# A change to a kernel

A Trainium2 kernel in raw Bass. Each change is traced through the code before it is run; then its result is given, and at the end why.

## The inputs

The reference program's inputs, by name, type and shape:

~~~text
x: float32 [4, 256, 256]
ctx_768: float32 [4, 4096, 192]
L0_xattn_Wq: float32 [256, 1024]
L0_xattn_Wk: float32 [192, 1024]
L0_xattn_Wv: float32 [192, 1024]
L0_xattn_Wo: float32 [1024, 256]
L0_xattn_bo: float32 [256]
L0_attn_q_w: float32 [256, 256]
L0_attn_k_w: float32 [256, 256]
L0_attn_v_w: float32 [256, 256]
L0_attn_Wq: float32 [16, 16, 16]
L0_attn_Wk: float32 [16, 16, 16]
L0_attn_g_w: float32 [256, 256]
L0_attn_g_b: float32 [256]
L0_attn_base_decay_logits: float32 [16, 16]
L0_attn_out_w: float32 [256, 256]
L0_attn_out_b: float32 [256]
L0_attn_ln_g: float32 [256]
L0_attn_ln_b: float32 [256]
L0_ffn_gate_w: float32 [8, 256]
L0_ffn_w1: float32 [8, 256, 256]
L0_ffn_b1: float32 [8, 256]
L0_ffn_w2: float32 [8, 256, 256]
L0_ffn_b2: float32 [8, 256]
L0_ffn_w3: float32 [8, 256, 256]
L0_ffn_b3: float32 [8, 256]
L0_ffn_sw1: float32 [512, 256]
L0_ffn_sw2: float32 [512, 256]
L0_ffn_sw3: float32 [256, 512]
~~~

## The kernel

This version passes the check below. Parts that the changes do not touch are left out, as marked.

~~~python
import concourse.bass as bass
from concourse import mybir
from contextlib import ExitStack
F32 = mybir.dt.float32
F32R = mybir.dt.float32r
ALU = mybir.AluOpType
ACT = mybir.ActivationFunctionType
AX = mybir.AxisListType
P = 128
DM = 256
ROWS = 256
RT = ROWS // P
KEYS = 4096
CTX = 192
HEADS = 16
DH = 64
CH = 512
NC = KEYS // CH
KT = CH // P
QH = 4
NG = HEADS // QH
EPS = 1e-5
MROW = 64
M2 = 96
def cross_attention(nc, nb, top, d):
    ctx = ExitStack()
    with ctx:
        def sb(name, shape, dt=F32):
            return ctx.enter_context(nc.sbuf_tensor(name, shape, dt))
        def sem(name):
            return ctx.enter_context(nc.semaphore(name))
        x1, ident, ones = top["x1"], top["ident"], top["ones"]
        NR = nb * RT
        C = sb("C", [P, 3, KEYS], F32R)
        craw = sb("craw", [P, 2, CH])
        KH = sb("KH", [P, 2, NC, CH], F32R)
        KL = sb("KL", [P, 2, NC, CH], F32R)
        V = sb("V", [P, NC * KT, QH * DH])
        PR = sb("PR", [P, 2, KT * ROWS])
        acc = sb("acc", [P, 2, KT * ROWS])
        wk = sb("wk", [P, 2, 4, P], F32R)
        wv = sb("wv", [P, 4, QH * DH], F32R)
        wq = sb("wq", [P, 2, 2, P])
        wo = sb("wo", [P, 2, 2, DM])
        Q1 = sb("Q1", [P, 2, 2, ROWS], F32R)
        Q2 = sb("Q2", [P, 2, 2, ROWS], F32R)
        qs = sb("qs", [P, ROWS])
        qh = sb("qh", [P, ROWS], F32R)
        amx = sb("amx", [P, 2, RT, NC])
        nmx = sb("nmx", [P, 2, RT])
        accf = sb("accf", [P, 2, ROWS])
        Ot = sb("Ot", [P, 2, ROWS])
        rl = sb("rl", [P, 2 * RT])
        zero = sb("zero", [P, 1])
        warm = sb("warm", [P, 1])
        xnT = sb("xnT_sb", [P, 2, ROWS])
        bo = sb("bo_sb", [P, DM])
        st6, mv, rs = sb("st6", [P, NR, 6]), sb("mv", [P, NR, 2]), sb("rs", [P, NR])
        flat = lambda t: t.rearrange("p a n -> p (a n)")
        xin = flat(PR[:, :, :]).rearrange("p (r n) -> p r n", n=DM)[:, 0:NR, :]
# ... lines 61 to 68 stand in the diff
        psS, psK, psA, psO, psV, psM = ps[:, 0:2, :], ps[:, 2, :], ps[:, 3:5, :], ps[:, 5, :], ps[:, 6, :], ps[:, 7, :]
        x_in, c_in = sem("x_in"), sem("c_in")
        wkraw_in, wvraw_in, wk_st, wv_st = sem("wkraw_in"), sem("wvraw_in"), sem("wk_st"), sem("wv_st")
        whi, wlo, xst, xn_in = sem("whi"), sem("wlo"), sem("xst"), sem("xn_in")
        init, filled = sem("init"), sem("filled")
        craw_in = [sem(f"craw_in{i}") for i in range(BUFS)]
        chi, cready = sem("chi"), sem("cready")
        wk_in = [sem(f"wk_in{i}") for i in range(2)]
        wq_in = [sem(f"wq_in{i}") for i in range(2)]
        wo_in = [sem(f"wo_in{i}") for i in range(2)]
        wv_in = sem("wv_in")
        k_ps, k_hi, k_lo = sem("k_ps"), sem("k_hi"), sem("k_lo")
        a_ps, a_max = sem("a_ps"), sem("a_max")
        s_ps, p_ready, pv_done = sem("s_ps"), sem("p_ready"), sem("pv_done")
        acc_done, fold_done = sem("acc_done"), sem("fold_done")
        o_sb = sem("o_sb")
        l_ps, rl_ready, out_ps, x_added = sem("l_ps"), sem("rl_ready"), sem("out_ps"), sem("x_added")
        q_ps, q_sb, q_hi, q_ready = sem("q_ps"), sem("q_sb"), sem("q_hi"), sem("q_ready")
        m_ready, m_ps, m_row = sem("m_ready"), sem("m_ps"), sem("m_row")
        v_ps, v_sb = sem("v_ps"), sem("v_sb")
        ln = norm_sems(sem, "n1")
        HS = 2 * 2 * NC
        V_JOB = {}
        for u in range(2 * NC):
            t = 18 + 9 * u // 5
# ... lines 94 to 103 stand in the diff
            def load_ctx(b, c, buf):
                sp.dma_start(crawb[buf], d["ctx"][bass.ds(b, 1), c].rearrange("o p t n -> p (o t) n")).then_inc(craw_in[buf], 16)
            def load_wk(p, slot):
                sp.dma_start(wk[:, slot, :, :].bitcast(F32), d["wk_split"][bass.ds(p, 1)].rearrange("o p t m -> p (o t) m")).then_inc(wk_in[slot], 16)
            def load_wq(p, slot):
                sp.dma_start(wq[:, slot, :, :], d["wq"][bass.ds(p, 1)].rearrange("o p t m -> p (o t) m")).then_inc(wq_in[slot], 16)
            def load_wo(p, slot):
                sp.dma_start(wo[:, slot, :, :], d["wo"][bass.ds(p, 1)].rearrange("o p h m -> p (o h) m")).then_inc(wo_in[slot], 16)
            def load_wv(g):
                sp.dma_start(wv[:].bitcast(F32), d["wv_split"][bass.ds(g, 1)].rearrange("o p t m -> p (o t) m")).then_inc(wv_in, 16)
            def load_xnT(b):
                sp.dma_start(xnT[:], d["xnT"][bass.ds(b, 1)].rearrange("o p t n -> p (o t) n")).then_inc(xn_in, 16)
            sp.dma_start(xin, d["x"]).then_inc(x_in, 16)
            sp.dma_start(rawk, d["wk"]).then_inc(wkraw_in, 16)
            load_ctx(0, 0, 0)
            sp.dma_start(ident[:], d["ident"]).then_inc(c_in, 16)
            sp.dma_start(rawv, d["wv"]).then_inc(wvraw_in, 16)
            load_ctx(0, 1, 1)
            load_ctx(0, 2, 2)
# ... lines 123 to 170 stand in the diff
            bank = lambda r: ps[:, r % 4, :]
            pe.wait_ge(c_in, 32)
            transpose_rows(pe, ln, NR, lambda r: x1[:, RT + r, :], bank, ident)
            pe.wait_ge(ln["t_sb"], NR)
            def split_product(out, stationary, moving):
                for i, (w, c) in enumerate([(0, 0), (0, 1), (2, 0), (1, 2), (3, 2)]):
                    mm = pe.matmul(out, stationary(w, c), moving(w, c), start=(i == 0), stop=(i == 4))
                return mm
            def project_q(slot):
                for t in range(2):
                    mm = pe.matmul(psM[:, 0:ROWS], wq[:, slot, t, :], xnT[:, t, :], start=(t == 0), stop=(t == 1))
                mm.then_inc(q_ps, 1)
            def project_k(slot, c):
                split_product(psK, lambda w, _: wk[:, slot, w, :], lambda _, k: C[:, k, c * CH:c * CH + CH]).then_inc(k_ps, 1)
            def guess(slot, h, c, before):
                for t in range(RT):
                    if before is not None:
                        pe.wait_ge(a_max, before + t - 1)
                    pe.matmul(psA[:, t, :], Q1[:, slot, h, t * P:t * P + P], KH[:, h, c, :],
                              start=True, stop=True).then_inc(a_ps, 1)
            def project_v(u):
                for k in range(2):
                    t = 2 * u + k
                    mm = split_product(psV[:, k * 256:k * 256 + 256], lambda _, c: C[:, c, t * P:t * P + P],
                                       lambda w, _: wv[:, w, :])
                mm.then_inc(v_ps, 1)
            def scores_part(part, slot, h, c, k, start=True):
                out = psS[:, k // 2, (k % 2) * ROWS:(k % 2) * ROWS + ROWS]
                if part == 0:
                    return pe.matmul(out, KH[:, h, c, k * P:k * P + P], Q1[:, slot, h, :], start=start, stop=False, skip_group_check=True)
                return pe.matmul(out, KL[0:M2, h, c, k * P:k * P + P], Q2[0:M2, slot, h, :], start=False, stop=True, skip_group_check=True)
            def scores(slot, h, c):
                for k in range(KT):
                    scores_part(0, slot, h, c, k)
                    mm = scores_part(1, slot, h, c, k)
                mm.then_inc(s_ps, 1)
            def scores_without_max(slot, h):
                for k in range(KT):
                    scores_part(0, slot, h, 0, k, start=(k % 2 == 0))
            def scores_with_max(slot, h):
                for k in range(KT):
                    mm = scores_part(1, slot, h, 0, k)
                mm.then_inc(s_ps, 1)
            def weighted_sum(hd, h, c):
                for k in range(KT):
                    half = k % 2
                    mm = pe.matmul(psO[half * DH:half * DH + DH, h * ROWS:h * ROWS + ROWS], V[:, c * KT + k, hd * DH:hd * DH + DH],
                                   PR[:, h, k * ROWS:k * ROWS + ROWS],
                                   start=(c == 0 and k < 2 and h == 0), stop=(c == NC - 1 and k >= 2), skip_group_check=True)
                mm.then_inc(pv_done, 1)
            def row_sums():
                for h in range(2):
                    for t in range(RT):
                        mm = pe.matmul(psM[:, 2 * h + t:2 * h + t + 1], accf[:, h, t * P:t * P + P], ones[:, 0:1], start=True, stop=True)
                mm.then_inc(l_ps, 1)
            def project_out(slot, h):
                for t in range(RT):
                    mm = pe.matmul(psM[:, t * DM:t * DM + DM], Ot[:, h, t * P:t * P + P], wo[:, slot, h, :], start=True, stop=True)
                mm.then_inc(out_ps, 1)
            def max_row(h):
                for t in range(RT):
                    mm = pe.matmul(psM[MROW:MROW + 1, ROWS + t * P:ROWS + t * P + P], nmx[:, h, t:t + 1], ident[:, :],
                                   start=True, stop=True)
                mm.then_inc(m_ps, 1)
# ... lines 235 to 260 stand in the diff
            pe.sem_inc(m_ps, 1)
# ... lines 262 to 274 stand in the diff
                        if t > 0 and pi == 0:
                            pe.wait_ge(v_sb, it * 16 + 2 * (u % (2 * NC) // 2) + 2)
                        if t % (2 * NC) == 1:
                            pe.wait_ge(o_sb, p + 1)
# ... lines 279 to 285 stand in the diff
                        project_k(nslot, c)
                    def next_guess(slot, k, n, c):
                        pe.wait_ge(k_hi, 4 * n + k + 3)
                        guess(slot, k, c, 4 * n + 2 * k)
# ... lines 290 to 318 stand in the diff
                        scores_without_max(pi, 1)
                        pe.wait_ge(m_row, 2 * p + 2)
                        scores_with_max(pi, 1)
                        sum_before()
                    else:
# ... lines 324 to 330 stand in the diff
                            sum_before()
                            next_guess(nslot, 1, nchunk - 1, c - 1)
# ... lines 333 to 339 stand in the diff
                        row_sums()
                    if c in (3, 4) and h == 0:
                        pe.wait_ge(rl_ready, p + 1)
                        pe.wait_ge(x_added, 4 * p + 2 * (c - 3) + 4)
                        pe.wait_ge(wo_in[nslot], (it + 1) * 16)
                        project_out(nslot, c - 3)
            loops(pe, quad)
            pairs = nb * HEADS // 2
# ... lines 348 to 354 stand in the diff
            pe.wait_ge(o_sb, pairs + 1)
            for h in range(2):
                pe.wait_ge(x_added, 4 * pairs + 2 * h + 4)
                project_out(1, h)
        @block.scalar
# ... lines 360 to 366 stand in the diff
            def keys_hi(c, h):
                own = slice(h * DH, h * DH + DH)
                act.activation(KH[own, h, c, :], psK[own], ACT.Copy).then_inc(k_hi, 1)
            def keys_hi_twice(c, before):
                for h in range(2):
                    own, other = slice(h * DH, h * DH + DH), slice((1 - h) * DH, (1 - h) * DH + DH)
                    act.wait_ge(k_hi, before + h + 1)
                    act.activation(KH[other, h, c, :], KH[own, h, c, :].bitcast(F32), ACT.Copy).then_inc(k_hi, 1)
            def scale_q():
                act.activation(qs[:], psM[:, 0:ROWS], ACT.Copy, scale=float(DH) ** -0.5).then_inc(q_sb, 1)
            def copy_max(slot, h):
                act.activation(Q2[MROW:MROW + 1, slot, h, :], psM[MROW:MROW + 1, ROWS:2 * ROWS], ACT.Copy).then_inc(m_row, 1)
            def first_context_hi(c):
                act.wait_ge(craw_in[c % BUFS], 16 * (c // BUFS) + 16)
# ... lines 381 to 420 stand in the diff
                    act.wait_ge(pv_done, T + 1)
                    act.wait_ge(acc_done, T + 1)
                    act.activation(PR[:, h, :], flat(psS), ACT.Exp).then_inc(p_ready, 1)
# ... lines 424 to 430 stand in the diff
                        keys_hi(c, 1)
                        keys_hi_twice(c, 4 * nchunk)
                    if last and 4 <= t < 4 + 2 * NC and h == 0:
                        k = (t - 4) // 2
                        act.wait_ge(craw_in[0], 16 * -(-NC // BUFS) + (b * NC + k + 1) * 16)
                        act.wait_ge(k_ps, NC * (it * 2 + 1) + k + 1)
                        context_hi(k, 0)
            loops(act, quad)
            pairs = nb * HEADS // 2
            act.wait_ge(pv_done, pairs * 2 * NC + 2)
            act.wait_ge(out_ps, 2 * pairs + 1)
            act.activation(flat(Ot[:, :, :]), psO, ACT.Copy).then_inc(o_sb, 1)
        @block.vector
        def _(dve):
            def context_lo(c, buf):
                k = slice(c * CH, c * CH + CH)
                dve.tensor_tensor(C[:, 1, k], crawb[buf][:, 0, :], C[:, 0, k].bitcast(F32), ALU.subtract)
                dve.tensor_tensor(C[DH:, 2, k], crawb[buf][DH:, 1, :], C[DH:, 2, k].bitcast(F32), ALU.subtract).then_inc(cready, 1)
            def keys_lo(c, h):
                dve.tensor_tensor(KL[0:DH, h, c, :], psK[h * DH:h * DH + DH], KH[h * DH:h * DH + DH, h, c, :].bitcast(F32), ALU.subtract).then_inc(k_lo, 1)
            def chunk_max(h, c, t):
                dve.tensor_reduce(amx[:, h, t, c:c + 1], psA[:, t, :], AX.X, ALU.max).then_inc(a_max, 1)
            def negate_max(h):
                dve.tensor_reduce(nmx[:, h, :], amx[:, h, :, :], AX.X, ALU.max, negate=True).then_inc(m_ready, 1)
            def copy_v(u):
                dve.tensor_copy(flat(V[:, 2 * u:2 * u + 2, :]), psV).then_inc(v_sb, 1)
            def split_q(slot, before):
                dve.tensor_copy(qh[:], qs[:]).then_inc(q_hi, 1)
                dve.wait_ge(q_hi, before + 1)
                for h in range(2):
                    own = slice(h * DH, h * DH + DH)
                    dve.tensor_copy(Q1[0:DH, slot, h, :], qh[own, :].bitcast(F32))
                    dve.tensor_copy(Q2[0:DH, slot, h, :], qh[own, :].bitcast(F32))
                    ins = dve.tensor_tensor(Q1[DH:, slot, h, :], qs[own, :], qh[own, :].bitcast(F32), ALU.subtract)
                ins.then_inc(q_ready, 1)
# ... lines 466 to 478 stand in the diff
            split_q(0, 0)
# ... lines 480 to 507 stand in the diff
                                dve.wait_ge(m_ready, 2 * p + 2)
                            for r in range(RT):
                                dve.wait_ge(a_ps, 4 * n + 2 * k + r + 1)
                                chunk_max(k, (c - 1) % NC, r)
                            if c == 0:
                                dve.wait_ge(a_max, 4 * n + 2 * k + 2)
                                dve.wait_ge(m_ps, 2 * p + 1)
                                negate_max(k)
                                if k == 0:
# ... lines 517 to 523 stand in the diff
                        if c < NC - 1:
# ... lines 525 to 531 stand in the diff
                    if c == 2 and h == 0:
                        dve.wait_ge(l_ps, p + 1)
                        dve.wait_ge(x_added, 4 * p + 4)
                        dve.reciprocal(rl[:, :], psM[:, 0:2 * RT]).then_inc(rl_ready, 1)
                    if c in (3, 4) and h == 0:
                        k = c - 3
                        dve.wait_ge(rl_ready, p + 1)
                        dve.wait_ge(out_ps, 2 * p + k + 2)
                        dve.wait_ge(x_added, 4 * p + 2 * k + 4)
                        add_rows((p + NC - 1) // NC, k)
                    if last and 4 <= t < 4 + 2 * NC and h == 0:
                        k = (t - 4) // 2
                        dve.wait_ge(chi, b * NC + NC + k + 1)
                        context_lo(k, 0)
            def add_rows(slot, h):
                for t in range(RT):
                    row = x1[:, bass.ds(slot * RT + t, 1), :].rearrange("p o n -> p (o n)")
                    dve.scalar_tensor_tensor(out=row, in0=psM[:, t * DM:t * DM + DM], scalar=rl[:, 2 * h + t:2 * h + t + 1], in1=row,
                                             op0=ALU.mult, op1=ALU.add).then_inc(x_added, 1)
            dve.wait_ge(filled, 6)
            dve.sem_inc(x_added, 4)
            loops(dve, quad)
            pairs = nb * HEADS // 2
            dve.wait_ge(l_ps, pairs + 1)
            dve.wait_ge(x_added, 4 * pairs + 4)
            dve.reciprocal(rl[:, :], psM[:, 0:2 * RT]).then_inc(rl_ready, 1)
            dve.wait_ge(rl_ready, pairs + 1)
            for h in range(2):
                dve.wait_ge(out_ps, 2 * pairs + h + 2)
                dve.wait_ge(x_added, 4 * pairs + 2 * h + 4)
                add_rows(nb, h)
            dve.wait_ge(x_added, 4 * pairs + 8)
        @block.gpsimd
        def _(pool):
            pool.memset(ones[:], 1.0)
            pool.memset(zero[:], 0.0)
            pool.memset(accf[:, :, :], 1.0)
            pool.memset(x1[:, 0:RT, :], 0.0).then_inc(filled, 1)
            pool.wait_ge(filled, 1)
# ... lines 571 to 577 stand in the diff
            pool.wait_ge(filled, 4)
            pool.wait_ge(init, 1)
            pool.memset(PR[:, 1, :], 0.0).then_inc(filled, 1)
            pool.wait_ge(xst, 16 * nb)
            pool.wait_ge(xn_in, 16)
            pool.memset(V[:, 28:32, :], 0.0).then_inc(filled, 1)
            pool.wait_ge(cready, NC)
# ... lines 585 to 591 stand in the diff
                    pool.wait_ge(p_ready, T + 2)
                    if c == 0:
                        pool.wait_ge(fold_done, 4 * p + 2 * h + 2)
                        pool.tensor_tensor(acc[:, h, :], PR[:, h, :], zero[:, 0:1].to_broadcast([P, KT * ROWS]), ALU.add).then_inc(acc_done, 1)
                    else:
                        pool.wait_ge(acc_done, T + 1)
                        pool.tensor_tensor(acc[:, h, :], acc[:, h, :], PR[:, h, :], ALU.add).then_inc(acc_done, 1)
                    if c == NC - 1:
                        pool.wait_ge(acc_done, T + 3)
                        pool.tensor_tensor(acc[:, h, 0:512], acc[:, h, 0:512], acc[:, h, 512:1024], ALU.add).then_inc(fold_done, 1)
                        pool.wait_ge(fold_done, 4 * p + 2 * h + 5)
                        pool.wait_ge(l_ps, p + 1)
                        pool.tensor_tensor(accf[:, h, :], acc[:, h, 0:256], acc[:, h, 256:512], ALU.add).then_inc(fold_done, 1)
            loops(pool, quad)
def norm_sems(sem, name):
    return {k: sem(f"{name}_{k}") for k in ("stats", "mean", "var", "sqrt", "rstd", "normed", "t_ps", "t_sb")}
def norm_vector(dve, s, tiles, src, dst, st6, mv, rs, ready=None):
    for r in range(tiles):
        if ready:
            ready(r)
        dve.bn_stats(st6[:, r, :], src(r)).then_inc(s["stats"], 1)
    for r in range(tiles):
        dve.wait_ge(s["stats"], r + 1)
        dve.bn_aggr(mv[:, r, :], st6[:, r, :]).then_inc(s["mean"], 1)
    dve.wait_ge(s["mean"], tiles)
    dve.tensor_scalar(rs[:], mv[:, :, 1], EPS, None, ALU.add).then_inc(s["var"], 1)
    dve.wait_ge(s["sqrt"], 1)
    dve.reciprocal(rs[:], rs[:]).then_inc(s["rstd"], 1)
    dve.wait_ge(s["rstd"], 1)
    for r in range(tiles):
        dve.tensor_scalar(dst(r), src(r), mv[:, r, 0:1], rs[:, r:r + 1], ALU.subtract, ALU.mult).then_inc(s["normed"], 1)
def norm_sqrt(act, s, rs):
    act.wait_ge(s["var"], 1)
    act.activation(rs[:], rs[:], ACT.Sqrt).then_inc(s["sqrt"], 1)
def transpose_rows(pe, s, tiles, src, bank, ident):
    for r in range(tiles):
        pe.wait_ge(s["normed"], r + 1)
# ... lines 629 to 633 left out
def copy_rows(act, s, tiles, bank, dst):
    for r in range(tiles):
        act.wait_ge(s["t_ps"], r + 1)
        act.activation(dst[:, :, r * P:r * P + P], bank(r)[:, 0:2 * P].rearrange("p (t n) -> p t n", t=2), ACT.Copy).then_inc(s["t_sb"], 1)
def recurrence(nc, nb, top, d):
    x1, ident = top["x1"], top["ident"]
    NR = nb * RT
    N = nb * ROWS
    HALVES = max(1, N // 512)
    W = N // HALVES
    G = 2
    ctx = ExitStack()
    with ctx:
# ... lines 647 to 686 left out
        v_ps, kv_ready, m_done, qm_ready, y_ps, y_sb = (sem(x) for x in ("vb_ps", "kv_ready", "m_done", "qm_ready", "y_ps", "y_sb"))
        o_ps, h_ready, scaled, fin = sem("o_ps"), sem("h_ready"), sem("scaled"), sem("fin2")
        ub = sem("ub")
        pairs = [(g, hf) for g in range(G) for hf in range(HALVES)]
        NJ = len(pairs)
# ... lines 692 to 705 left out
        bank = lambda r: ps[:, 4 + r % 4, :]
        @block.tensor
        def _(pe):
# ... lines 709 to 716 left out
            for n, (g, hf) in enumerate(pairs):
# ... lines 718 to 737 left out
            def broadcast_v(j, g, dd):
# ... lines 739 to 742 left out
                mm.then_inc(v_ps, 1)
# ... lines 744 to 769 left out
        def _(act):
# ... lines 771 to 775 left out
            act.activation(selvr[:, :, :], selv[:, :, :], ACT.Copy).then_inc(selr, 1)
            for n, (g, hf) in enumerate(pairs):
# ... lines 778 to 782 left out
                act.activation(vh[:, g, cols(hf)], ps[:, 4, 0:W], ACT.Copy).then_inc(vhi, 1)
                act.wait_ge(r_ps, 2 * n + 1)
                act.activation(qr[:, g, cols(hf)], ps[:, 6, 0:W], ACT.Copy).then_inc(qr_ready, 1)
            for g in range(G):
                act.wait_ge(y_ps, 16 * g + 16)
                act.activation(yT[:, g, :].rearrange("p (a n) -> p a n", a=HALVES), ps[:, 4 + 2 * g:4 + 2 * g + HALVES, 0:W], ACT.Copy).then_inc(y_sb, 1)
            norm_sqrt(act, lo, rsc)
        @block.vector
        def _(dve):
# ... lines 792 to 796 left out
            for n, (g, hf) in enumerate(pairs):
# ... lines 798 to 804 left out
                dve.tensor_tensor(vl[:, g, cols(hf)], ps[:, 4, 0:W], vh[:, g, cols(hf)].bitcast(F32), ALU.subtract).then_inc(vlo, 1)
# ... lines 806 to 811 left out
            for j in range(32):
# ... lines 813 to 815 left out
                dve.wait_ge(v_ps, j + 1)
# ... lines 817 to 849 left out
def experts(nc, nb, top, d, out):
    x2, ident = top["x1"], top["ident"]
    NR = nb * RT
    N = nb * ROWS
    HALVES = max(1, N // 512)
# ... lines 855 to 857 left out
    with ctx:
# ... lines 859 to 897 left out
        bank = lambda r: ps[:, 4 + r % 4, :]
# ... lines 899 to 903 left out
        def _(sp):
# ... lines 905 to 919 left out
            with sp.Fori(0, E // 2 - 1) as i:
# ... lines 921 to 929 left out
        def _(pe):
# ... lines 931 to 973 left out
            with pe.Fori(0, E // 2) as i:
# ... lines 975 to 986 left out
        def _(act):
# ... lines 988 to 999 left out
            for r in range(NR):
                act.wait_ge(wm_ps, r + 1)
                act.activation(wmT[:, r * P:r * P + P], ps[0:2 * E, 6 + r % 2, 0:P], ACT.Copy).then_inc(wm_sb, 1)
# ... lines 1003 to 1009 left out
            with act.Fori(0, E // 2) as i:
# ... lines 1011 to 1013 left out
        def _(dve):
# ... lines 1015 to 1024 left out
            link(dve.tensor_tensor(lg[:, :, :], logits, rows(mx), ALU.subtract))
# ... lines 1026 to 1073 left out
            with dve.Fori(0, E // 2) as i:
# ... lines 1075 to 1082 left out
        def _(pool):
            pool.wait_ge(t1_ready, 1)
            pool.sem_inc(y_ready, NJ)
            with pool.Fori(0, E) as e:
# ... lines 1087 to 1090 left out
def build(nc, nb, d, x1_out):
    top_ctx = ExitStack()
    with top_ctx:
        def sb(name, shape, dt=F32):
            return top_ctx.enter_context(nc.sbuf_tensor(name, shape, dt))
        x1 = sb("x1", [P, (nb + 1) * RT, DM])
        top = dict(x1=x1, ident=sb("ident_sb", [P, P]), ones=sb("ones_sb", [P, 1]))
        cross_attention(nc, nb, top, d)
        recurrence(nc, nb, top, d)
        experts(nc, nb, top, d, x1_out)
NB = 4
SCRATCH = {"xnT": (NB, P, 2, ROWS), "wk_split": (HEADS // 2, P, 4, P), "wv_split": (NG, P, 4, QH * DH), "wm_rows": (16, NB * ROWS)}
def layout(I, nb):
# ... lines 1104 to 1107 left out
    x, ctx = I["x"][:nb], I["ctx_768"][:nb]
    A["x"] = x.reshape(nb * RT, P, DM).transpose(1, 0, 2)
    t = ctx.transpose(0, 2, 1)
    c = np.stack([t[:, :P], np.concatenate([t[:, P:], t[:, P:]], 1)], 2)
    A["ctx"] = c.reshape(nb, P, 2, NC, CH).transpose(0, 3, 1, 2, 4)
    rows = lambda W: np.stack([W[:P], np.concatenate([W[P:], W[P:]], 0)], 1)
    A["wk"] = rows(I["L0_xattn_Wk"]).reshape(P, 2048)
    A["wv"] = rows(I["L0_xattn_Wv"]).reshape(P, 2048)
    A["wq"] = I["L0_xattn_Wq"].reshape(2, P, HEADS // 2, P).transpose(2, 1, 0, 3)
    wo = I["L0_xattn_Wo"].reshape(HEADS // 2, 2, 1, DH, DM)
    A["wo"] = rep(wo, (HEADS // 2, 2, 2, DH, DM)).reshape(HEADS // 2, 2, P, DM).transpose(0, 2, 1, 3)
# ... lines 1119 to 1165 left out
~~~

## The check

Each version is built for the chip and then run in the instruction-level simulator with its race detector on. The run must end, and the outputs must be finite and agree with the reference within bounds. A version can fail by a data race, a semaphore race, a deadlock, NaN or inf, wrong values, a read of memory that it has not written, or a refusal by the build. The simulator fills memory that was never written with NaN and refuses most reads of bytes that still belong to an earlier tile.

## Change 1, to the kernel above

~~~diff
--- before.py
+++ after.py
@@ -61,8 +61,8 @@
         raw = flat(V[:, :, :])
         rawk, rawv = raw[:, 0:2048], raw[:, 2048:4096]
         xnT_all = raw[:, 6144:6144 + 2 * nb * ROWS].rearrange("p (t n) -> p t n", t=2)
-        khf = KH[:, :, :, :].rearrange("p h c n -> p (h c n)")
-        klf = KL[:, :, :, :].rearrange("p h c n -> p (h c n)")
+        kh = KH[:, :, NC // 2:, :].rearrange("p s c n -> p s (c n)")
+        kl = KL[:, :, NC // 2:, :].rearrange("p s c n -> p s (c n)")
         crawb = [craw[:, :, :]] + [acc[:, h, :].rearrange("p (a n) -> p a n", a=2) for h in range(2)]
         BUFS = len(crawb)
         ps = ctx.enter_context(nc.psum_tensor("ps1", [P, 8, 512], F32))
@@ -94,10 +94,14 @@
             V_JOB[t % HS] = (u, t < HS)
         V_FIRST = sum(late for _, late in V_JOB.values())
         def loops(eng, quad):
-            with eng.Fori(0, nb) as b:
-                with eng.Fori(0, NG - 1) as g:
-                    quad(b * NG + g, b, g, False)
-                quad(b * NG + (NG - 1), b, NG - 1, True)
+            if nb > 1:
+                with eng.Fori(0, nb - 1) as b:
+                    with eng.Fori(0, NG - 1) as g:
+                        quad(b * NG + g, b, g, False, False)
+                    quad(b * NG + (NG - 1), b, NG - 1, True, False)
+            with eng.Fori(0, NG - 1) as g:
+                quad(g + (nb - 1) * NG, nb - 1, g, False, False)
+            quad(nb * NG - 1, nb - 1, NG - 1, False, True)
         block = ctx.enter_context(nc.Block())
         @block.sync
         def _(sp):
@@ -123,48 +127,57 @@
             sp.dma_start(bo[:], d["bo"]).then_inc(c_in, 16)
             for p in range(2):
                 load_wq(p, p)
-            kh = khf[:, 0:4096].bitcast(F32).rearrange("p (t h m) -> p t h m", t=4, h=HEADS // 2)
-            kl = klf[:, 0:4096].bitcast(F32).rearrange("p (t g m) -> p t g m", t=4, g=NG)
+            wks = kh.bitcast(F32).rearrange("p s (t h m) -> p s t h m", t=2, h=HEADS // 2)
+            wvs = kl.bitcast(F32).rearrange("p s (t g m) -> p s t g m", t=2, g=NG)
             sp.wait_ge(wlo, 1)
             for p in range(2):
-                sp.dma_start(wk[:, p, :, :].bitcast(F32), kh[:, :, p, :]).then_inc(wk_in[p], 16)
+                for k in range(2):
+                    sp.dma_start(wk[:, p, 2 * k:2 * k + 2, :].bitcast(F32), wks[:, k, :, p, :]).then_inc(wk_in[p], 16)
             for t in range(4):
-                sp.dma_start(d["wk_split"][:, :, t, :].rearrange("h p m -> p h m"), kh[:, t, :, :]).then_inc(wk_st, 16)
+                sp.dma_start(d["wk_split"][:, :, t, :].rearrange("h p m -> p h m"), wks[:, t // 2, t % 2, :, :]).then_inc(wk_st, 16)
+            def load_first_ctx(c):
+                sp.wait_ge(cready, c - BUFS + 1)
+                load_ctx(0, c, c % BUFS)
+            load_first_ctx(BUFS)
             sp.wait_ge(ln["t_sb"], NR)
             sp.dma_start(xnT[:], xnT_all[:, :, 0:ROWS]).then_inc(xn_in, 16)
             sp.wait_ge(wlo, 2)
-            sp.dma_start(wv[:].bitcast(F32), kl[:, :, 0, :]).then_inc(wv_in, 16)
+            for k in range(2):
+                sp.dma_start(wv[:, 2 * k:2 * k + 2, :].bitcast(F32), wvs[:, k, :, 0, :]).then_inc(wv_in, 16)
+            load_first_ctx(BUFS + 1)
+            load_first_ctx(BUFS + 2)
             for t in range(4):
-                sp.dma_start(d["wv_split"][:, :, t, :].rearrange("g p m -> p g m"), kl[:, t, :, :]).then_inc(wv_st, 16)
+                sp.dma_start(d["wv_split"][:, :, t, :].rearrange("g p m -> p g m"), wvs[:, t // 2, t % 2, :, :]).then_inc(wv_st, 16)
             for b in range(nb):
                 sp.dma_start(d["xnT"][b], xnT_all[:, :, b * ROWS:b * ROWS + ROWS]).then_inc(xst, 16)
             load_wo(NC - 1, 1)
             load_wo(0, 0)
-            for c in range(BUFS, NC):
-                sp.wait_ge(cready, c - BUFS + 1)
-                load_ctx(0, c, c % BUFS)
+            for c in range(BUFS + 3, NC):
+                load_first_ctx(c)
             sp.wait_ge(wk_st, 64)
             sp.wait_ge(wv_st, 64)
             sp.wait_ge(xst, 16 * nb)
-            def quad(it, b, g, last):
+            def quad(it, b, g, last, final):
                 for pi in range(2):
                     p = it * 2 + pi
                     of_next = lambda k: (g * 2 + pi + k) % (HEADS // 2)
-                    sp.wait_ge(k_ps, NC * p + NC)
-                    load_wk(of_next(2), pi)
-                    sp.wait_ge(q_ps, p + 1)
-                    load_wq(of_next(2), pi)
-                    if pi == 1:
+                    if not final:
+                        sp.wait_ge(k_ps, NC * p + NC)
+                        load_wk(of_next(2), pi)
+                        sp.wait_ge(q_ps, p + 1)
+                        load_wq(of_next(2), pi)
+                    if pi == 1 and not final:
                         sp.wait_ge(v_ps, it * 16 + 16)
                         load_wv((g + 1) % NG)
                     if last and pi == 0:
                         sp.wait_ge(q_ps, p + 2)
-                        load_xnT((b + 1) % nb)
+                        load_xnT(b + 1)
                         for c in range(NC):
                             sp.wait_ge(cready, b * NC + NC + c)
-                            load_ctx((b + 1) % nb, c, 0)
-                    sp.wait_ge(out_ps, 2 * p + 3)
-                    load_wo(of_next(1), (pi + 1) % 2)
+                            load_ctx(b + 1, c, 0)
+                    if not (final and pi == 1):
+                        sp.wait_ge(out_ps, 2 * p + 3)
+                        load_wo(of_next(1), (pi + 1) % 2)
             loops(sp, quad)
         @block.tensor
         def _(pe):
@@ -235,26 +248,28 @@
             pe.wait_ge(xn_in, 16)
             pe.wait_ge(wq_in[0], 16)
             project_q(0)
-            pe.wait_ge(wk_in[0], 16)
+            pe.wait_ge(wk_in[0], 32)
             for c in range(NC):
                 pe.wait_ge(cready, c + 1)
                 if c > 0:
                     pe.wait_ge(k_lo, 2 * c)
                     pe.wait_ge(k_hi, 4 * c)
                 project_k(0, c)
-                for u in range(2 * c, min(2 * c + 2, V_FIRST)):
-                    if u == 0:
-                        pe.wait_ge(wv_in, 16)
-                        pe.wait_ge(wlo, 2)
-                    else:
-                        pe.wait_ge(v_sb, u)
-                    project_v(u)
                 if c > 0:
                     if c == 1:
                         pe.wait_ge(q_ready, 1)
-                    for h in range(2):
-                        pe.wait_ge(k_hi, 4 * (c - 1) + h + 3)
-                        guess(0, h, c - 1, 4 * (c - 1) + 2 * h if 2 * (c - 1) + h > 0 else None)
+                    pe.wait_ge(k_hi, 4 * (c - 1) + 3)
+                    guess(0, 0, c - 1, 4 * (c - 1) if c > 1 else None)
+                if c < V_FIRST:
+                    if c == 0:
+                        pe.wait_ge(wv_in, 32)
+                        pe.wait_ge(wlo, 2)
+                    else:
+                        pe.wait_ge(v_sb, c)
+                    project_v(c)
+                if c > 0:
+                    pe.wait_ge(k_hi, 4 * (c - 1) + 4)
+                    guess(0, 1, c - 1, 4 * (c - 1) + 2)
             pe.wait_ge(filled, 6)
             pe.sem_inc(pv_done, 1)
             pe.sem_inc(out_ps, 1)
@@ -262,13 +277,14 @@
             for half in range(2):
                 pe.matmul(psO[half * DH:half * DH + DH, :], V[:, 31, DH:2 * DH], PR[:, 1, 0:2 * ROWS],
                           start=True, stop=False, skip_group_check=True)
-            def quad(it, b, g, last):
+            def quad(it, b, g, last, final):
                 for t in range(HS):
                     pi, c, h = t // (2 * NC), t % (2 * NC) // 2, t % 2
                     p, T = it * 2 + pi, it * HS + t
                     nslot = (pi + 1) % 2
                     chunk = NC * p + c
                     nchunk = chunk + NC
+                    more = not (final and pi == 1)
                     def sum_before():
                         pe.wait_ge(p_ready, T + 1)
                         u = (t - 1) % HS
@@ -279,7 +295,7 @@
                         weighted_sum(u // (2 * NC) * 2 + u % 2, u % 2, u % (2 * NC) // 2)
                     def next_keys():
                         if c == 0:
-                            pe.wait_ge(wk_in[nslot], (it + 1 + pi) * 16)
+                            pe.wait_ge(wk_in[nslot], (it + 2 + pi) * 16)
                         if last and pi == 1:
                             pe.wait_ge(cready, b * NC + NC + c + 1)
                         pe.wait_ge(k_lo, 2 * nchunk)
@@ -290,29 +306,33 @@
                     def v_job():
                         u, ahead = V_JOB[t]
                         if u == 0:
-                            pe.wait_ge(wv_in, (it + 1) * 16 + 16)
+                            pe.wait_ge(wv_in, (it + 3) * 16)
                         pe.wait_ge(v_sb, (it + ahead) * 16 + u)
                         project_v(u)
+                    v_now = t in V_JOB and not (final and V_JOB[t][1])
                     if c == 0 and h == 0:
-                        pe.wait_ge(wq_in[nslot], (it + 1 + pi) * 16)
-                        if last and pi == 1:
-                            pe.wait_ge(xn_in, (b + 2) * 16)
                         pe.wait_ge(x_added, 4 * p + 4)
-                        project_q(nslot)
+                        if more:
+                            pe.wait_ge(wq_in[nslot], (it + 1 + pi) * 16)
+                            if last and pi == 1:
+                                pe.wait_ge(xn_in, (b + 2) * 16)
+                            project_q(nslot)
                         next_guess(pi, 0, nchunk - 1, NC - 1)
                         sum_before()
                         next_guess(pi, 1, nchunk - 1, NC - 1)
                         pe.wait_ge(p_ready, T + 1)
                         scores_without_max(pi, 0)
                         pe.wait_ge(m_ready, 2 * p + 1)
-                        pe.wait_ge(q_sb, p + 2)
+                        if more:
+                            pe.wait_ge(q_sb, p + 2)
                         max_row(0)
-                        if t in V_JOB:
+                        if v_now:
                             v_job()
                         pe.wait_ge(m_row, 2 * p + 1)
                         scores_with_max(pi, 0)
                     elif c == 0:
-                        next_keys()
+                        if more:
+                            next_keys()
                         pe.wait_ge(m_ready, 2 * p + 2)
                         max_row(1)
                         pe.wait_ge(p_ready, T + 1)
@@ -324,7 +344,9 @@
                         pe.wait_ge(k_lo, 2 * chunk + h + 1)
                         pe.wait_ge(p_ready, T + 1)
                         scores(pi, h, c)
-                        if h == 0:
+                        if not more:
+                            sum_before()
+                        elif h == 0:
                             if c == 1:
                                 pe.wait_ge(q_ready, p + 2)
                             next_guess(nslot, 0, nchunk - 1, c - 1)
@@ -333,7 +355,7 @@
                         else:
                             next_keys()
                             sum_before()
-                    if t in V_JOB and not (c == 0 and h == 0):
+                    if v_now and not (c == 0 and h == 0):
                         v_job()
                     if c == 2 and h == 0:
                         pe.wait_ge(fold_done, 4 * p + 4)
@@ -348,7 +370,7 @@
             pe.wait_ge(p_ready, pairs * 2 * NC + 1)
             weighted_sum(QH - 1, 1, NC - 1)
             pe.wait_ge(fold_done, 4 * pairs + 4)
-            pe.wait_ge(q_sb, pairs + 1)
+            pe.wait_ge(x_added, 4 * pairs + 4)
             row_sums()
             pe.wait_ge(rl_ready, pairs + 1)
             pe.wait_ge(wo_in[1], (nb * NG + 1) * 16)
@@ -360,7 +382,7 @@
         def _(act):
             norm_sqrt(act, ln, rs)
             act.wait_ge(wkraw_in, 16)
-            act.activation(khf[:, 0:2048], rawk, ACT.Copy).then_inc(whi, 1)
+            act.activation(kh[:, 0, :], rawk, ACT.Copy).then_inc(whi, 1)
             copy_rows(act, ln, NR, lambda r: ps[:, r % 4, :], xnT_all)
             def context_hi(c, buf):
                 act.activation(C[:, 0:3:2, c * CH:c * CH + CH], crawb[buf], ACT.Copy).then_inc(chi, 1)
@@ -381,40 +403,43 @@
                 context_hi(c, c % BUFS)
             first_context_hi(0)
             act.wait_ge(wvraw_in, 16)
-            act.activation(klf[:, 0:2048], rawv, ACT.Copy).then_inc(whi, 1)
+            act.activation(kl[:, 0, :], rawv, ACT.Copy).then_inc(whi, 1)
             for c in range(1, BUFS):
                 first_context_hi(c)
             act.wait_ge(q_ps, 1)
             scale_q()
-            act.wait_ge(wk_st, 64)
-            act.wait_ge(wk_in[0], 16)
-            act.wait_ge(wk_in[1], 16)
             for c in range(NC):
-                if c + BUFS < NC:
-                    first_context_hi(c + BUFS)
+                if c == NC // 2:
+                    act.wait_ge(wk_st, 64)
+                    act.wait_ge(wk_in[0], 32)
+                    act.wait_ge(wk_in[1], 32)
                 act.wait_ge(k_ps, c + 1)
                 keys_hi(c, 0)
                 keys_hi(c, 1)
                 keys_hi_twice(c, 4 * c)
+                if c + BUFS < NC:
+                    first_context_hi(c + BUFS)
             act.wait_ge(filled, 6)
             act.sem_inc(p_ready, 1)
-            def quad(it, b, g, last):
+            def quad(it, b, g, last, final):
                 for t in range(HS):
                     pi, c, h = t // (2 * NC), t % (2 * NC) // 2, t % 2
                     p, T = it * 2 + pi, it * HS + t
                     nchunk = NC * (p + 1) + c
+                    more = not (final and pi == 1)
                     if t == 0:
                         act.activation(warm[:], zero[:], ACT.Exp)
                     if c == 0 and h == 0:
-                        act.wait_ge(q_ps, p + 2)
-                        act.wait_ge(q_ready, p + 1)
-                        scale_q()
+                        if more:
+                            act.wait_ge(q_ps, p + 2)
+                            act.wait_ge(q_ready, p + 1)
+                            scale_q()
                         act.wait_ge(m_ps, 2 * p + 2)
                         copy_max(pi, 0)
                         act.wait_ge(pv_done, T + 2)
                         act.wait_ge(out_ps, 2 * p + 1)
                         act.activation(flat(Ot[:, :, :]), psO, ACT.Copy).then_inc(o_sb, 1)
-                    if c == 0 and h == 1:
+                    if c == 0 and h == 1 and more:
                         act.wait_ge(k_ps, nchunk + 1)
                         keys_hi(c, 0)
                     act.wait_ge(s_ps, T + 1)
@@ -424,7 +449,7 @@
                     if c == 0 and h == 0:
                         act.wait_ge(m_ps, 2 * p + 3)
                         copy_max(pi, 1)
-                    if h == 1:
+                    if h == 1 and more:
                         if c > 0:
                             act.wait_ge(k_ps, nchunk + 1)
                             keys_hi(c, 0)
@@ -466,13 +491,13 @@
             dve.wait_ge(x_in, 16)
             norm_vector(dve, ln, NR, lambda r: xin[:, r, :], lambda r: x1[:, RT + r, :], st6, mv, rs)
             dve.wait_ge(whi, 1)
-            dve.tensor_tensor(khf[:, 2048:4096], rawk, khf[:, 0:2048].bitcast(F32), ALU.subtract).then_inc(wlo, 1)
+            dve.tensor_tensor(kh[:, 1, :], rawk, kh[:, 0, :].bitcast(F32), ALU.subtract).then_inc(wlo, 1)
             def first_context_lo(c):
                 dve.wait_ge(chi, c + 1)
                 context_lo(c, c % BUFS)
             first_context_lo(0)
             dve.wait_ge(whi, 2)
-            dve.tensor_tensor(klf[:, 2048:4096], rawv, klf[:, 0:2048].bitcast(F32), ALU.subtract).then_inc(wlo, 1)
+            dve.tensor_tensor(kl[:, 1, :], rawv, kl[:, 0, :].bitcast(F32), ALU.subtract).then_inc(wlo, 1)
             for c in range(1, BUFS):
                 first_context_lo(c)
             dve.wait_ge(q_sb, 1)
@@ -480,28 +505,31 @@
             dve.wait_ge(ln["t_ps"], NR)
             dve.wait_ge(c_in, 32)
             dve.tensor_tensor(x1[:, RT:, :], xin, bo[:, :].unsqueeze(1).to_broadcast([P, NR, DM]), ALU.add).then_inc(init, 1)
-            dve.wait_ge(wv_st, 64)
-            dve.wait_ge(wv_in, 16)
             for c in range(NC):
-                if c + BUFS < NC:
-                    first_context_lo(c + BUFS)
-                for u in range(2 * c, min(2 * c + 2, V_FIRST)):
-                    dve.wait_ge(v_ps, u + 1)
-                    copy_v(u)
+                if c == NC // 2:
+                    dve.wait_ge(wv_st, 64)
+                    dve.wait_ge(wv_in, 32)
+                if c < NC - 1:
+                    for h in range(2):
+                        dve.wait_ge(k_hi, 4 * c + h + 1)
+                        keys_lo(c, h)
                 for h in range(2):
                     if c > 0:
                         for t in range(RT):
                             dve.wait_ge(a_ps, 4 * (c - 1) + 2 * h + t + 1)
                             chunk_max(h, c - 1, t)
-                    if c < NC - 1:
-                        dve.wait_ge(k_hi, 4 * c + h + 1)
-                        keys_lo(c, h)
-            def quad(it, b, g, last):
+                    if h == 0 and c < V_FIRST:
+                        dve.wait_ge(v_ps, c + 1)
+                        copy_v(c)
+                if c + BUFS < NC:
+                    first_context_lo(c + BUFS)
+            def quad(it, b, g, last, final):
                 for t in range(HS):
                     pi, c, h = t // (2 * NC), t % (2 * NC) // 2, t % 2
                     p = it * 2 + pi
                     nchunk = NC * (p + 1) + c
-                    if h == 0:
+                    more = not (final and pi == 1)
+                    if h == 0 and (more or c == 0):
                         n = nchunk - 1
                         for k in range(2):
                             if c == 1:
@@ -517,7 +545,7 @@
                                     for j in range(2):
                                         dve.wait_ge(k_hi, 4 * n + j + 1)
                                         keys_lo(NC - 1, j)
-                    else:
+                    elif h == 1 and more:
                         if c == 0:
                             dve.wait_ge(q_sb, p + 2)
                             split_q((pi + 1) % 2, p + 1)
@@ -525,7 +553,7 @@
                             for j in range(2):
                                 dve.wait_ge(k_hi, 4 * nchunk + j + 1)
                                 keys_lo(c, j)
-                    if t in V_JOB:
+                    if t in V_JOB and not (final and V_JOB[t][1]):
                         u, ahead = V_JOB[t]
                         dve.wait_ge(v_ps, (it + ahead) * 16 + u + 1)
                         copy_v(u)
@@ -571,7 +599,7 @@
             pool.memset(Q2[MROW:M2].bitcast(F32), 0.0).then_inc(filled, 1)
             pool.wait_ge(filled, 2)
             pool.wait_ge(wv_st, 64)
-            pool.wait_ge(wv_in, 16)
+            pool.wait_ge(wv_in, 32)
             pool.memset(KL[MROW:M2].bitcast(F32), 0.0).then_inc(filled, 1)
             pool.wait_ge(filled, 3)
             pool.memset(KL[MROW:MROW + 1].bitcast(F32), 1.0).then_inc(filled, 1)
@@ -585,7 +613,7 @@
             pool.wait_ge(filled, 6)
             pool.sem_inc(acc_done, 2)
             pool.sem_inc(fold_done, 4)
-            def quad(it, b, g, last):
+            def quad(it, b, g, last, final):
                 for t in range(HS):
                     pi, c, h = t // (2 * NC), t % (2 * NC) // 2, t % 2
                     p, T = it * 2 + pi, it * HS + t
~~~

### Trace

1. Hunks in order.
 - `khf/klf` become `kh/kl`, the upper half (chunks 4..7) of KH and KL, with axis s=0 hi and s=1 lo.
 - `loops` peels the last batch and a `final` quad.
 - SP: wk and wv each load in two DMAs, so `wk_in` and `wv_in` start at 32. Context loads 3, 4 and 5 move earlier. The final quad skips loads.
 - PE prologue: one V job per chunk, placed between the two guesses.
 - PE quad: `more` and `v_now` guards, shifted `wk_in`/`wv_in` thresholds, and a tail wait on `x_added` in place of `q_sb`.
 - ACT and DVE: the store waits move to c == 4, context work moves to the loop end, and the `more` guards appear.
 - Pool: `wv_in` 32 and a new signature.

2. Staging shapes. KH is [P,2,8,512], so `kh` is [P,2,2048]. With t=2, h=8, m is 128; for wv with g=4, m is 256. The old t index 0..3 equals (t//2, t%2). `wks[:, k, :, p, :]` is [P,2,128], matching `wk[:, p, 2 * k:2 * k + 2, :]`. Contents and order are kept, and every free-axis step stays inside a row, as the Trainium skill's SBUF page requires (partitions from dim 0 only).

3. Can keys for chunks 0..3 overwrite staged weights now that the waits come later? ACT writes `KH[own, h, c, :]` with c<4 while staging holds c>=4. At `c == NC // 2` ACT waits `wk_st` 64 and both `wk_in` at 32, which covers all four wk loads and four stores. DVE does the same with `wv_st` 64 and `wv_in` 32 before `keys_lo(4, h)`. Pool's memset of KL rows 64..95 waits for both as well. The overlap closes on these full-count waits; the DMA page says that only the full increment means the data has landed, and 32 is the full count of two transfers.

4. V as raw space. `copy_v(u)` for u=0..7 writes floats 0..4095, which are rawk and rawv. DVE passed `whi` 2 and its own subtracts before the loop, and PE passed `wlo` 2 before `project_v(0)`, whose `v_ps` gates `copy_v(0)`. xnT_all begins at 6144 and is untouched.

5. V job counts. t = 18 + 9u//5 gives 18,19,21,23,25,27,28,30 for u=0..7 and 32..45 for u=8..15, so V_FIRST is 8. `if c < V_FIRST` runs all eight, one per chunk. Job 7 needs tokens 14 and 15, in context chunk 3; `cready` 8 is already waited there. For smaller c, chunk c//2 is covered by `cready` c+1.

6. Does the reordered prologue deadlock?
 - SP `load_first_ctx(3)` needs `cready` 1, which needs rawk, ident, bo, the norm and the transposes, all loaded earlier. Loads 4 and 5 need `cready` 2 and 3, reachable before the DVE loop and before SP's later DMAs except wv, xnT and wk, which precede.
 - c=0: PE does project_k(0) (`wk_in[0]` 32) and project_v(0). ACT does keys_hi, then context_hi(3) with `craw_in[0]` 32. DVE does keys_lo, copy_v(0), context_lo(3), giving `cready` 4, which frees load 6.
 - c=1: PE does project_k(1) (`k_lo` 2, `k_hi` 4), guess h0, project_v(1) (`v_sb` 1), guess h1. DVE does keys_lo(1), chunk_max h0, copy_v(1), chunk_max h1. The orders agree.
 - c=4: `k_lo` 8 comes from DVE iteration 3, after context_lo(5) at the end of iteration 2, using load 5, already issued. DVE and ACT then wait only for DMAs already issued.
 - c=7: no keys_lo; chunk_max h0, copy_v(7), chunk_max h1 match PE. No cycle appears.

7. psA reuse. With c=2, guess h0 waits `a_max` at 4+t-1 = 3, 4, the maxima of the previous h1 tiles; h1 waits 5, 6. Only the very first guess passes None. Banks 3 and 4 are free then, since `t_sb` NR was waited.

8. Raw context buffers. Load c waits `cready` c-2, so the subtraction of chunk c-3 is done, and that itself followed `chi`. Each `craw_in[i]` receives one load at a time; counts for buffer 0 are 16, 32, 48, matching `16 * -(-NC // BUFS)` later.

9. Weight thresholds. Slot 1 at pi=0 has 32+16·it = (it+2)·16. Slot 0 at pi=1 has 32+16(it+1) = (it+3)·16. wv for the next group is 32+16(it+1) = (it+3)·16. Could a later load satisfy an early 32 wait on ACT? The first slot 0 reload waits `k_ps` 8, and project_k(7) waits `k_hi` 28, issued after ACT's c == 4 waits. The wv reload waits `v_ps` 16, beyond `filled` 6 and DVE's wait. Ordered.

10. Loop ranges. Batches 0..2 run with b+1 up to 3. Batch 3 uses it 12..14, then 15 with last=False, final=True. The quad bodies of all five engines take five arguments. With `final`, SP skips the wk, wq and wv loads. Pair 31's wk[1] and wq[1] were loaded in it=14, pi=1; group 3's wv was loaded in it=14. For wo, slot 1 is still reloaded at pair 30, giving (nb·NG+1)·16 for the PE tail; slot 0 is at 256 for pair 31's `(it + 1) * 16`.

11. Final pair, p=31. Chunk 7 keys were projected in pair 30; ACT's keys_hi_twice ran there. At c=0, PE still makes both last guesses, and DVE's `(more or c == 0)` performs those maxima, the negation and keys_lo(7). For c>0, PE runs scores and exactly one sum_before per t. Ahead jobs are dropped on PE and DVE by the same condition.

12. Removed waits. Is psM still protected without `q_sb` p+2 before `max_row(0)`? There is no project_q, so the last bank 7 reader is add_rows, covered by `x_added` 4p+4; the previous copy_max was waited through `m_row`. In the tail, `q_sb` reaches only 32, so 33 would never arrive; `x_added` 4·32+4 equals the initial 4 plus four per pair, and gates row_sums after DVE's last psM read. ACT's skipped `q_ready` guards only the qs write that is skipped too.

13. Forecast: every suspicion closed. Riskiest is writing KH/KL keys while the upper halves still hold weights; it closes on the waits at `if c == NC // 2:`. Left-out lines near the DVE keys_lo at c=0 stay unjudged. The version is expected to pass.

Verdict before the run: it passes the check (chance of passing: 88 in 100).

### Result

The version passed the check.

## Why change 1 passed

A near version failed with a data race:

~~~text
PsumBankConflict: PSUM bank conflict (core 0): PE WRITE(ps1) and the earlier DVE READ(ps1) both use PSUM bank 7, partitions 0-31, and nothing orders them: the earlier instruction is DVE instruction #2333 and engine PE is only synchronized with DVE instructions through #2331.
[cut]
~~~

From that version to this one:

~~~diff
--- before.py
+++ after.py
@@ -371,4 +371,5 @@
             weighted_sum(QH - 1, 1, NC - 1)
             pe.wait_ge(fold_done, 4 * pairs + 4)
+            pe.wait_ge(x_added, 4 * pairs + 4)
             row_sums()
             pe.wait_ge(rl_ready, pairs + 1)
~~~

The easiest place to break is the tail's `row_sums()`, which writes psM (PSUM bank 7) after the final quad. DVE's `add_rows` reads that bank through `in0=psM[...]`. In pair 31 the PE waits `x_added` only up to 4·31+2+4 = 130, before `project_out` of the second head. The last two reads carry `x_added` to 131 and 132.

Earlier, the later `next_guess` and `next_keys` calls in every pair waited on `a_max` and `k_lo`, which DVE increments after those reads in its own order. The old tail wait, `q_sb`, covered `scale_q`, not those reads. `more` removes the guesses and keys after c == 0 from the final pair, and `v_now` drops its late V jobs, so no later PE wait there needs a DVE increment made after those reads; the `k_lo` waits before `scores` that remain count earlier ones. `pe.wait_ge(x_added, 4 * pairs + 4)` waits for exactly 132 and restores the order.

The near version lacks only that line. Its message reports a PE write and an earlier DVE read in bank 7, with the PE synchronized through #2331 but not #2333. The pair is likely `row_sums` against the second head's last `add_rows`; the message gives no source lines. The checker's message sets the rule. The Trainium skill's PSUM page likewise calls for semaphores per bank and quadrant.

On a chip. No chip run of this version is shown, and a pass in the simulator leaves that open.

The trace in hindsight. Step 12 decided it: it counts `x_added` as the initial 4 plus four for each of 32 pairs, 132, and says that this gates `row_sums` after DVE's last psM read. The near run supports that reason. The trace did not notice that the old order came from the `a_max` and `k_lo` waits of the guesses and keys that `more` removes.

Only the end of step 13 is false: no lines near the DVE `keys_lo` at c=0 are left out, since the kernel listing and the diff together print them all, so step 11's `keys_lo(7)` can be checked there. The pass settles, for the simulator, the doubts over staged weights in KH and KL and over the prologue order.

To carry over. When a peeled last iteration drops look-ahead work, list the semaphore waits that went with it, and check that the tail still waits for the last reader of each PSUM bank it rewrites.
